# Order in which ScalarE rounds the attention and FFN weights during the first step

A Trainium2 kernel in raw Bass, reviewed for correctness before it was run.

## The reference

~~~python
import numpy as np
import jax
import jax.numpy as jnp
def _softmax(x, axis=-1):
    return jax.nn.softmax(x, axis=axis)
def _gelu(x):
    return jax.nn.gelu(x, approximate=True)
def _silu(x):
    return jax.nn.silu(x)
def _sigmoid(x):
    return jax.nn.sigmoid(x)
def _layernorm(x, axis=-1, eps=1e-05):
    m = jnp.mean(x, axis=axis, keepdims=True)
    v = jnp.var(x, axis=axis, keepdims=True)
    return (x - m) / jnp.sqrt(v + eps)
def _scatter_add(tgt, idx, src, axis=0):
    return tgt.at[idx].add(src)
def _segment_sum(src, seg, n):
    return jax.ops.segment_sum(src, seg, n)
kernel_name = 'mk_vit_tower_d1_tok_img1024_r4_75a554'
def setup_inputs(seed: int=0):
    np.random.seed(seed)
    _w = jnp.asarray
    def _rec_inputs():
        import jax
        import jax.numpy as jnp
        _rk = jax.random.key(seed)
        x = -0.00016672 + 0.999947 * jax.random.normal(jax.random.fold_in(_rk, 1), (64, 3, 224, 224), jnp.float32)
        return x
    x = _rec_inputs()
    def _L0_tok_setup():
        import jax, jax.numpy as jnp
        import numpy as np
        P = 16
        DIM = 256
        CH = 3
        H = W_IMG = 96
        BATCH = 64
        PATCH_DIM = CH * P * P
        def positional_embedding(dim):
            d = dim // 2
            w = jnp.power(10000.0 * jnp.ones(d, dtype=jnp.float32), 2.0 * jnp.arange(d, dtype=jnp.float32) / d)
            sin = jnp.sin(w)
            cos = jnp.cos(w)
            return jnp.stack([sin, cos], axis=1).reshape(-1)
        key = jax.random.key(seed)
        k1, k2, k3 = jax.random.split(key, 3)
        x = jax.random.normal(k1, (BATCH, CH, H, W_IMG), dtype=jnp.float32)
        W = jax.random.normal(k2, (DIM, PATCH_DIM), dtype=jnp.float32) * (1.0 / np.sqrt(PATCH_DIM))
        b = jax.random.normal(k3, (DIM,), dtype=jnp.float32) * 0.02
        return {'x': x, 'W': W, 'b': b}
    _L0_tok_all = _L0_tok_setup()
    _L0_tok_in = {k: v for k, v in _L0_tok_all.items() if k in ('W', 'b')}
    del _L0_tok_all
    def _L0_attn_setup():
        import jax, jax.numpy as jnp
        import numpy as np
        D_MODEL = 256
        SCALE = float(np.sqrt(D_MODEL))
        key = jax.random.key(seed)
        k1, k2, k3 = jax.random.split(key, 3)
        input_data = jax.random.normal(k1, (4, 512, D_MODEL), dtype=jnp.float32)
        qk = jax.random.normal(k2, (D_MODEL, D_MODEL), dtype=jnp.float32) / SCALE
        ov = jax.random.normal(k3, (D_MODEL, D_MODEL), dtype=jnp.float32) / SCALE
        return {'input_data': input_data, 'qk': qk, 'ov': ov}
    _L0_attn_all = _L0_attn_setup()
    _L0_attn_in = {k: v for k, v in _L0_attn_all.items() if k in ('qk', 'ov')}
    del _L0_attn_all
    def _L0_ffn_setup():
        import jax, jax.numpy as jnp
        import numpy as np
        DIM = 256
        def _reference_tuple_inner(x, W_r, W_k, W_v, mu_r, mu_k):
            B, T, C = x.shape
            x_prev = jnp.concatenate([jnp.zeros((B, 1, C), x.dtype), x[:, :-1, :]], axis=1)
            xr = mu_r * x + (1.0 - mu_r) * x_prev
            xk = mu_k * x + (1.0 - mu_k) * x_prev
            r = jax.nn.sigmoid(jnp.einsum('btc,dc->btd', xr, W_r))
            k = jnp.einsum('btc,dc->btd', xk, W_k)
            k_act = jnp.square(jax.nn.relu(k))
            out = r * jnp.einsum('btc,dc->btd', k_act, W_v)
            new_state = x[:, -1, :]
            return (out, new_state)
        key = jax.random.key(seed)
        ks = jax.random.split(key, 6)
        B, T, C = (8, 512, DIM)
        x = jax.random.normal(ks[0], (B, T, C), dtype=jnp.float32)
        s = 1.0 / np.sqrt(C)
        W_r = jax.random.uniform(ks[1], (C, C), jnp.float32, -s, s)
        W_k = jax.random.uniform(ks[2], (C, C), jnp.float32, -s, s)
        W_v = jax.random.uniform(ks[3], (C, C), jnp.float32, -s, s)
        mu_r = jax.random.uniform(ks[4], (C,), jnp.float32)
        mu_k = jax.random.uniform(ks[5], (C,), jnp.float32)
        return {'x': x, 'W_r': W_r, 'W_k': W_k, 'W_v': W_v, 'mu_r': mu_r, 'mu_k': mu_k}
    _L0_ffn_all = _L0_ffn_setup()
    _L0_ffn_in = {k: v for k, v in _L0_ffn_all.items() if k in ('W_r', 'W_k', 'W_v', 'mu_r', 'mu_k')}
    del _L0_ffn_all
    return {'x': x, 'L0_tok_W': _L0_tok_in['W'], 'L0_tok_b': _L0_tok_in['b'], 'L0_attn_qk': _L0_attn_in['qk'], 'L0_attn_ov': _L0_attn_in['ov'], 'L0_ffn_W_r': _L0_ffn_in['W_r'], 'L0_ffn_W_k': _L0_ffn_in['W_k'], 'L0_ffn_W_v': _L0_ffn_in['W_v'], 'L0_ffn_mu_r': _L0_ffn_in['mu_r'], 'L0_ffn_mu_k': _L0_ffn_in['mu_k']}
def reference(x, L0_tok_W, L0_tok_b, L0_attn_qk, L0_attn_ov, L0_ffn_W_r, L0_ffn_W_k, L0_ffn_W_v, L0_ffn_mu_r, L0_ffn_mu_k):
    import jax
    import jax.numpy as jnp
    def _L0_tok_ref(x, W, b):
        import jax, jax.numpy as jnp
        import numpy as np
        P = 16
        DIM = 256
        CH = 3
        H = W_IMG = 96
        BATCH = 64
        PATCH_DIM = CH * P * P
        def positional_embedding(dim):
            d = dim // 2
            w = jnp.power(10000.0 * jnp.ones(d, dtype=jnp.float32), 2.0 * jnp.arange(d, dtype=jnp.float32) / d)
            sin = jnp.sin(w)
            cos = jnp.cos(w)
            return jnp.stack([sin, cos], axis=1).reshape(-1)
        n, c, h_full, w_full = x.shape
        h, w = (h_full // P, w_full // P)
        patches = x.reshape(n, c, h, P, w, P)
        patches = patches.transpose(0, 2, 4, 3, 5, 1)
        patches = patches.reshape(n, h * w, P * P * c)
        y = jnp.einsum('npd,ed->npe', patches, W) + b
        pos = positional_embedding(DIM)
        return y + pos
    def _L0_attn_ref(input_data, qk, ov):
        import jax, jax.numpy as jnp
        import numpy as np
        D_MODEL = 256
        SCALE = float(np.sqrt(D_MODEL))
        S = input_data.shape[1]
        scores = jnp.einsum('bsd,de,bte->bst', input_data, qk, input_data) / SCALE
        causal = jnp.tril(jnp.ones((S, S), dtype=bool))
        scores = jnp.where(causal, scores, -jnp.inf)
        attn = jax.nn.softmax(scores, axis=-1)
        return jnp.einsum('bst,btd,de->bse', attn, input_data, ov)
    def _L0_ffn_ref(x, W_r, W_k, W_v, mu_r, mu_k):
        import jax, jax.numpy as jnp
        import numpy as np
        DIM = 256
        def _reference_tuple_inner(x, W_r, W_k, W_v, mu_r, mu_k):
            B, T, C = x.shape
            x_prev = jnp.concatenate([jnp.zeros((B, 1, C), x.dtype), x[:, :-1, :]], axis=1)
            xr = mu_r * x + (1.0 - mu_r) * x_prev
            xk = mu_k * x + (1.0 - mu_k) * x_prev
            r = jax.nn.sigmoid(jnp.einsum('btc,dc->btd', xr, W_r))
            k = jnp.einsum('btc,dc->btd', xk, W_k)
            k_act = jnp.square(jax.nn.relu(k))
            out = r * jnp.einsum('btc,dc->btd', k_act, W_v)
            new_state = x[:, -1, :]
            return (out, new_state)
        return _reference_tuple_inner(x, W_r, W_k, W_v, mu_r, mu_k)[0]
    h = _L0_tok_ref(x, L0_tok_W, L0_tok_b)
    h = h + _L0_attn_ref(_layernorm(h, axis=-1), L0_attn_qk, L0_attn_ov)
    h = h + _L0_ffn_ref(_layernorm(h, axis=-1), L0_ffn_W_r, L0_ffn_W_k, L0_ffn_W_v, L0_ffn_mu_r, L0_ffn_mu_k)
    return h
_drawn_inputs = setup_inputs
def setup_inputs(seed=0):
    import zlib
    import numpy as np
    out = dict(_drawn_inputs(seed))
    spreads = {}
    factors = {'L0_tok_b': 2.85, 'L0_ffn_W_r': 2.709, 'L0_ffn_mu_r': 8.0}
    for name, (base, spread) in spreads.items():
        noise = np.random.default_rng([zlib.crc32(name.encode()), seed]).standard_normal(out[name].shape)
        drawn = base * np.exp(spread * noise) if base else spread * noise
        out[name] = jnp.asarray(drawn.astype(out[name].dtype))
    for name, factor in factors.items():
        out[name] = (out[name] * factor).astype(out[name].dtype)
    return out
~~~

## The kernel before

This version read memory that it had not written, or went out of bounds:

~~~text
RuntimeError: Attempt to read data for sbuf tensor ovH (id: 25) accessed memory that's uninitialized
~~~

~~~python
from contextlib import ExitStack
import concourse.bass as bass
from concourse import mybir
import numpy as np
F32 = mybir.dt.float32
F32R = mybir.dt.float32r
ALU = mybir.AluOpType
ACT = mybir.ActivationFunctionType
AX = mybir.AxisListType
N, CH, IMG, PS, D = 64, 3, 224, 16, 256
G = IMG // PS
T = G * G
TT = T // 2
PAIR = 2 * T
DC = D // 128
PIXELS = CH * PS * PS
PC = PIXELS // 128
PG = PC // 2
STEPS = N // 2
SCALE = 1.0 / 16.0
EPS = 1e-5
MASKED = -(2.0 ** 126)
UNROLL = 2
PEELED = 5
LOOPED = (STEPS - 2 - PEELED) // UNROLL * UNROLL
LAST = 3
WARM = {(0, "Z"): 40, (1, "X6"): 10, (2, "X6"): 14, (STEPS, "Y5"): 6, (STEPS, "X6"): 8, (STEPS, "X7"): 6,
        (STEPS, "Y2"): 30, (STEPS, "Y4"): 8, (STEPS + 1, "Y5"): 16, (STEPS + 1, "Y3"): 10}
Z_PLAN = {"X1": [], "Y3r": [(0, range(PC))], "X2": [(1, range(3))], "Y2": [], "X4": [(1, range(3, PC))]}
Z_PLANS = {0: {"X1": [(0, range(PC)), (1, (0,))], "Y3r": [], "X2": [(1, (1, 2))], "Y2": [], "X4": [(1, range(3, PC))]},
           1: {"X1": [(0, range(PC))], "Y3r": [(1, (0,))], "X2": [(1, (1, 2))], "Y2": [], "X4": [(1, range(3, PC))]}}
class At:
    def __init__(self, off, base=None):
        self.off, self.base = off, base
    def __add__(self, k):
        return At(self.off + k, self.base)
    def times(self, k, c=0):
        return k * self.off + c if self.base is None else self.base * k + (k * self.off + c)
def due(count):
    return not isinstance(count, int) or count > 0
def live(s):
    if s.base is not None:
        return True, True, True, True, True
    k = s.off
    return k + 1 < STEPS, k < STEPS, 1 <= k <= STEPS, 2 <= k <= STEPS + 1, 3 <= k <= STEPS + 2
def mixes(X, xr, xk):
    return (xr, xk) if X else (xk, xr)
def block_kernel(nc, x, Wp, b, qk, ov, Wr, Wk, Wv, mu_r, mu_k, pos, out):
    with ExitStack() as ctx:
        def sb(name, shape, dt=F32):
            return ctx.enter_context(nc.sbuf_tensor(name, shape, dt))
        def ps(name):
            return ctx.enter_context(nc.psum_tensor(name, [128, 2, 512], F32))
        def sem(name):
            return ctx.enter_context(nc.semaphore(name))
        ident = sb("ident", [128, 128])
        mask_f = sb("mask_f", [TT, 2, TT])
        ident_r = sb("ident_r", [TT, TT], F32R)
        mask_r = sb("mask_r", [TT, 2, TT], F32R)
        minus_half = sb("minus_half", [TT, 4])
        bias = sb("bias", [128, DC])
        pos_s = sb("pos_s", [128, DC])
        mur = sb("mur", [128, DC])
        muk = sb("muk", [128, DC])
        raw_p = sb("raw_p", [128, PC, D])
        WpH, WpL = sb("WpH", [128, PC, D], F32R), sb("WpL", [128, PC, D], F32R)
        raw = [sb(f"raw_{n}", [128, DC, D]) for n in ("qk", "ov", "Wr", "Wk", "Wv")]
        qkH, qkL = sb("qkH", [128, DC, D], F32R), sb("qkL", [128, DC, D], F32R)
        ovH, ovL = sb("ovH", [128, DC, D], F32R), sb("ovL", [128, DC, D], F32R)
        WrH, WrL = sb("WrH", [128, DC, D], F32R), sb("WrL", [128, DC, D], F32R)
        WkH, WkL = sb("WkH", [128, DC, D], F32R), sb("WkL", [128, DC, D], F32R)
        WvH, WvL = sb("WvH", [128, DC, D], F32R), sb("WvL", [128, DC, D], F32R)
        mix_weights = list(zip(raw, (qkH, ovH, WrH, WkH, WvH), (qkL, ovL, WrL, WkL, WvL)))
        pix = [sb(f"pix{k}", [128, PC, PAIR]) for k in range(2)]
        patH, patL = sb("patH", [128, PC, PAIR], F32R), sb("patL", [128, PC, PAIR], F32R)
        hT = sb("hT", [128, DC, PAIR])
        h = [sb(f"h{k}", [TT, 4, D]) for k in range(2)]
        xn = sb("xn", [TT, 4, D])
        xnTH, xnTL = sb("xnTH", [128, DC, PAIR], F32R), sb("xnTL", [128, DC, PAIR], F32R)
        qH, qL = sb("qH", [128, DC, PAIR], F32R), sb("qL", [128, DC, PAIR], F32R)
        VH, VL = sb("VH", [TT, 4, D], F32R), sb("VL", [TT, 4, D], F32R)
        P = sb("P", [TT, 2, 3 * TT])
        PTH, PTL = sb("PTH", [TT, 2, 3 * TT], F32R), sb("PTL", [TT, 2, 3 * TT], F32R)
        h2 = [sb(f"h2_{k}", [TT, 4, D]) for k in range(2)]
        xn2 = sb("xn2", [TT, 4, D])
        x2T = sb("x2T", [128, DC, 2, T + 1])
        dif = sb("dif", [128, DC, PAIR])
        xr, xk = sb("xr", [128, DC, PAIR]), sb("xk", [128, DC, PAIR])
        xrH, xrL = sb("xrH", [128, DC, PAIR], F32R), sb("xrL", [128, DC, PAIR], F32R)
        xkH, xkL = sb("xkH", [128, DC, PAIR], F32R), sb("xkL", [128, DC, PAIR], F32R)
        kk = sb("kk", [128, DC, PAIR])
        kkH, kkL = sb("kkH", [128, DC, PAIR], F32R), sb("kkL", [128, DC, PAIR], F32R)
        gate = sb("gate", [128, DC, PAIR])
        res = [sb(f"res{k}", [TT, 4, D]) for k in range(2)]
        stat = {v: sb(f"stat{v}", [TT, 4, 6]) for v in "XY"}
        mean_gap = {v: sb(f"mean_gap{v}", [TT, 4]) for v in "XY"}
        neg_mean2 = {v: sb(f"neg_mean2{v}", [TT, 4]) for v in "XY"}
        m2_eps = {v: sb(f"m2_eps{v}", [TT, 4]) for v in "XY"}
        var_eps = {v: sb(f"var_eps{v}", [TT, 4]) for v in "XY"}
        neg_mean = {v: sb(f"neg_mean{v}", [TT, 4]) for v in "XY"}
        rstd = {v: sb(f"rstd{v}", [TT, 4]) for v in "XY"}
        shift = {v: sb(f"shift{v}", [TT, 4]) for v in "XY"}
        neg_max = sb("neg_max", [TT, 2, 2])
        exp_bias = sb("exp_bias", [TT, 2, 2])
        row_sum = sb("row_sum", [TT, 2, 2])
        row_inv = sb("row_inv", [TT, 2, 2])
        psX, psW, psY, psZ = ps("psX"), ps("psW"), ps("psY"), ps("psZ")
        s_wp = [sem(f"wp_loaded{g}") for g in range(PG)]
        s_first = [sem(f"first_pair_loaded{g}") for g in range(PG)]
        s_w = [sem(f"weight_loaded{n}") for n in range(5)]
        s_cols = sem("columns_loaded")
        s_z0 = sem("memsets")
        s_const = sem("pool_constants")
        s_round = sem("ident_and_mask_rounded")
        s_zero = sem("x2T_zeroed")
        s_bias = sem("bias_summed")
        s_wph, s_wpl = sem("wp_high"), sem("wp_low")
        s_wh, s_wl = sem("weights_high"), sem("weights_low")
        s_pix = [sem(f"pix_loaded{k}") for k in range(2)]
        s_zh, s_zl = sem("patches_high"), sem("patches_low")
        s_zl_pool = sem("patches_low_by_pool")
        s_zp, s_ze = sem("embed_pe"), sem("embedded")
        s_x1, s_x2, s_x3, s_x4, s_x5, s_x6, s_x7 = (sem(f"x{k}_pe") for k in range(1, 8))
        s_h = sem("h_in_token_layout")
        s_bn = {v: sem(f"bn{v}") for v in "XY"}
        s_parts = {v: sem(f"variance_parts{v}") for v in "XY"}
        s_var = {v: sem(f"var{v}") for v in "XY"}
        s_rstd = {v: sem(f"rstd_done{v}") for v in "XY"}
        s_shift = {v: sem(f"shift_done{v}") for v in "XY"}
        s_norm = {v: sem(f"normed{v}_by_scalar") for v in "XY"}
        s_norm_dve = {v: sem(f"normed{v}_by_vector") for v in "XY"}
        s_x2h, s_x2l = sem("xnT_high"), sem("xnT_low")
        s_x3h, s_x3l = sem("q_high"), sem("q_low")
        s_vh, s_vl = sem("values_high"), sem("values_low")
        s_max, s_ebias, s_exp, s_inv = (
            sem("neg_max_done"), sem("exp_bias_done"), sem("exp_done"), sem("inverse_done"))
        s_pth, s_ptl = sem("expT_high"), sem("expT_low")
        s_h2 = sem("h2_done")
        s_y2, s_y3r, s_y3k, s_y4, s_y5 = (sem(f"y{k}_pe") for k in ("2", "3r", "3k", "4", "5"))
        s_x2T, s_dif = sem("x2T_done"), sem("dif_done")
        s_xr, s_xk = sem("xr_done"), sem("xk_done")
        s_xrh, s_xkh, s_xrl, s_xkl = sem("xr_high"), sem("xk_high"), sem("xr_low"), sem("xk_low")
        s_tanh, s_relu, s_kk, s_kkh, s_kkl = (
            sem("tanh_done"), sem("relu_done"), sem("square_done"), sem("square_high"), sem("square_low"))
        s_gated, s_sum = sem("gated"), sem("result")
        s_out = [sem(f"stored{k}") for k in range(2)]
        block = ctx.enter_context(nc.Block())
        def schedule(eng, prologue, step):
            prologue()
            for s in range(PEELED):
                step(At(s), s)
            with eng.Fori(0, LOOPED, UNROLL) as base:
                for j in range(UNROLL):
                    step(At(PEELED + j, base), PEELED + j)
            for s in range(PEELED + LOOPED, STEPS + LAST):
                step(At(s), s)
        @block.sync
        def _(sp):
            def prologue():
                for g in range(PG):
                    sp.dma_start(pix[0][:, 2 * g:2 * g + 2, :], x[0, :, 2 * g:2 * g + 2, :]).then_inc(s_first[g], 16)
                sp.wait_ge(s_first[PG - 1], 16)
                sp.dma_start(pix[1][:], x[1]).then_inc(s_pix[1], 16)
            def step(s, k):
                Z, X, U, V, W = live(s)
                w = s + -3
                if s.base is not None or s.off + 2 < STEPS:
                    pair = (s + 2).times(1)
                    if s.base is not None:
                        pair = nc.s_assert_within(pair, 0, STEPS - 1, skip_runtime_bounds_check_because=
                                                  "the loop's last step is STEPS - 3")
                    sp.wait_ge(s_zp, s.times(DC, DC))
                    src = x[bass.ds(pair, 1)].rearrange("n p c t -> p (n c) t")
                    sp.dma_start(pix[k % 2][:], src).then_inc(s_pix[k % 2], 16)
                if W:
                    sp.wait_ge(s_sum, w.times(2, 2))
                    dst = out[bass.ds(w.times(1), 1)].rearrange("w t p d -> p (w t) d")
                    sp.dma_start(dst, res[(k - 3) % 2][:]).then_inc(s_out[(k - 3) % 2], 16)
            schedule(sp, prologue, step)
            for k in range(2):
                sp.wait_ge(s_out[k], 16 * (STEPS // 2))
        @block.gpsimd
        def _(pool):
            def prologue():
                pool.memset(ident[:], 0.0).then_inc(s_z0, 1)
                pool.memset(mask_f[:], 0.0).then_inc(s_z0, 1)
                pool.memset(minus_half[:], -0.5).then_inc(s_const, 1)
                pool.wait_ge(s_z0, 2)
                pool.affine_select(out=ident[:], in_=ident[:], compare_op=ALU.not_equal, fill=1.0,
                                   base=0, pattern=[[-1, 128]], channel_multiplier=1).then_inc(s_const, 1)
                pool.affine_select(out=mask_f[:], in_=mask_f[:], compare_op=ALU.is_ge, fill=MASKED,
                                   base=0, pattern=[[0, 2], [-1, TT]], channel_multiplier=1).then_inc(s_const, 1)
                pool.wait_ge(s_const, 3)
                patches_low(At(0), 0)
            def patches_low(z, k):
                pool.wait_ge(s_zh, z.times(PG, 2))
                pool.tensor_tensor(patL[:, 2:4, :], pix[k % 2][:, 2:4, :], patH[:, 2:4, :].bitcast(F32),
                                   ALU.subtract).then_inc(s_zl_pool, 1)
            def rstd_of(v, a):
                pool.wait_ge(s_var[v], a.times(1, 1))
                pool.tensor_tensor(rstd[v][:], var_eps[v][:], minus_half[:], ALU.pow).then_inc(s_rstd[v], 1)
                pool.wait_ge(s_rstd[v], a.times(1, 1))
                pool.wait_ge(s_parts[v], a.times(5, 5))
                pool.tensor_tensor(shift[v][:], neg_mean[v][:], rstd[v][:], ALU.mult).then_inc(s_shift[v], 1)
            def low(c, full, high, o):
                return pool.tensor_tensor(o[:, c, :], full[:, c, :], high[:, c, :].bitcast(F32), ALU.subtract)
            def step(s, k):
                Z, X, U, V, W = live(s)
                u, v, w, z = s + -1, s + -2, s + -3, s + 1
                if Z:
                    patches_low(z, k + 1)
                if X:
                    rstd_of("X", s)
                if U:
                    rstd_of("Y", u)
                if V and X:
                    for c in range(DC):
                        pool.wait_ge(s_kkh, v.times(DC, c + 1))
                        low(c, kk, kkH, kkL).then_inc(s_kkl, 1)
                if U:
                    for c in range(DC):
                        pool.wait_ge(s_xrh, u.times(DC, c + 1))
                        low(c, xr, xrH, xrL).then_inc(s_xrl, 1)
                if U and X:
                    for c in range(DC):
                        pool.wait_ge(s_xkh, u.times(DC, c + 1))
                        low(c, xk, xkH, xkL).then_inc(s_xkl, 1)
            schedule(pool, prologue, step)
        @block.scalar
        def _(act):
            def copy(o, i):
                return act.activation(o, i, ACT.Copy)
            def patches_high(k, g):
                return copy(patH[:, 2 * g:2 * g + 2, :], pix[k % 2][:, 2 * g:2 * g + 2, :])
            def tokens(z, m):
                read = z.times(2)
                if due(read):
                    act.wait_ge(s_x1, read)
                act.wait_ge(s_zp, z.times(DC, m + 1))
                act.activation(hT[:, m, :], psZ[:, m, 0:PAIR], ACT.Identity, bias=bias[:, m:m + 1]).then_inc(s_ze, 1)
            def normed(v, a, src, dst):
                act.wait_ge(s_shift[v], a.times(1, 1))
                for t in (0, 1):
                    act.activation(dst[:, t, :], src[:, t, :], ACT.Identity,
                                   bias=shift[v][:, t:t + 1], scale=rstd[v][:, t:t + 1]).then_inc(s_norm[v], 1)
            def highs(a, s_src, src, dst, s_done):
                for c in range(DC):
                    act.wait_ge(s_src, a.times(DC, c + 1))
                    copy(dst[:, c, :], src[:, c, 0:PAIR]).then_inc(s_done, 1)
            def weight_high(n):
                act.wait_ge(s_w[n], 16)
                copy(mix_weights[n][1][:], mix_weights[n][0][:]).then_inc(s_wh, 1)
            def prologue():
                for g in range(PG):
                    act.dma_start(raw_p[:, 2 * g:2 * g + 2, :], Wp[:, 2 * g:2 * g + 2, :]).then_inc(s_wp[g], 16)
                for dst, src in ((pos_s, pos), (bias, b), (mur, mu_r), (muk, mu_k)):
                    act.dma_start(dst[:], src).then_inc(s_cols, 16)
                act.wait_ge(s_const, 3)
                copy(ident_r[:], ident[0:TT, 0:TT]).then_inc(s_round, 1)
                copy(mask_r[:], mask_f[:]).then_inc(s_round, 1)
                for g in range(PG):
                    act.wait_ge(s_wp[g], 16)
                    copy(WpH[:, 2 * g:2 * g + 2, :], raw_p[:, 2 * g:2 * g + 2, :]).then_inc(s_wph, 1)
                    act.wait_ge(s_first[g], 16)
                    patches_high(0, g).then_inc(s_zh, 1)
                for n, w in enumerate((qk, ov, Wr, Wk, Wv)):
                    act.dma_start(raw[n][:], w).then_inc(s_w[n], 16)
                act.wait_ge(s_bias, 1)
                for m in range(DC):
                    tokens(At(0), m)
                weight_high(0)
            def step(s, k):
                Z, X, U, V, W = live(s)
                u, v, w, z = s + -1, s + -2, s + -3, s + 1
                def patch_group(g):
                    if Z:
                        if g == 0:
                            act.wait_ge(s_pix[(k + 1) % 2], z.times(8, 8 * ((k + 1) % 2)))
                            act.wait_ge(s_zp, z.times(DC))
                        patches_high(k + 1, g).then_inc(s_zh, 1)
                if k in Z_PLANS:
                    for g in range(PG):
                        patch_group(g)
                if U:
                    for i in range(2):
                        act.wait_ge(s_x6, u.times(2, i + 1))
                        copy(PTH[:, i, :], psW[0:TT, i, 0:3 * TT]).then_inc(s_pth, 1)
                if X:
                    read = s.times(4, -4)
                    if due(read):
                        act.wait_ge(s_h2, read)
                    for j in range(2):
                        act.wait_ge(s_x1, s.times(2, j + 1))
                        copy(h[k % 2][:, 2 * j:2 * j + 2, :],
                             psX[0:TT, j, :].rearrange("p (t d) -> p t d", t=2)).then_inc(s_h, 1)
                if k not in Z_PLANS:
                    for g in range(PG):
                        patch_group(g)
                def tanh(bank):
                    for c in range(DC):
                        act.wait_ge(s_y3r, v.times(DC, c + 1))
                        act.activation(gate[:, c, :], bank[:, c, 0:PAIR], ACT.Tanh, scale=0.5).then_inc(s_tanh, 1)
                if V and k != STEPS + 1:
                    tanh(psY)
                if X:
                    normed("X", s, h[k % 2], xn)
                if V:
                    for c in range(DC):
                        act.wait_ge(s_y3k, v.times(DC, c + 1))
                        act.activation(kk[:, c, :], psY[:, c, 0:PAIR], ACT.Relu).then_inc(s_relu, 1)
                if X:
                    highs(s, s_x2, psX, xnTH, s_x2h)
                if V:
                    highs(v, s_kk, kk, kkH, s_kkh)
                if k == STEPS + 1:
                    tanh(psW)
                if U:
                    normed("Y", u, h2[(k - 1) % 2], xn2)
                if Z:
                    tokens(z, 0)
                if X:
                    highs(s, s_x3, psX, qH, s_x3h)
                if k == 0:
                    for n in range(2, 5):
                        weight_high(n)
                if U:
                    mixed = u.times(DC)
                    if due(mixed):
                        act.wait_ge(s_xk, mixed)
                    else:
                        act.wait_ge(s_zero, 1)
                    for c in range(DC):
                        act.wait_ge(s_y2, u.times(DC, c + 1))
                        copy(x2T[:, c, :, 1:T + 1],
                             psY[:, c, 0:PAIR].rearrange("p (i t) -> p i t", i=2)).then_inc(s_x2T, 1)
                if k == 0:
                    weight_high(1)
                if X:
                    for i in range(2):
                        act.wait_ge(s_x5, s.times(2, i + 1))
                        copy(VH[:, 2 * i:2 * i + 2, :],
                             psW[0:TT, i, :].rearrange("p (t d) -> p t d", t=2)).then_inc(s_vh, 1)
                if U:
                    for mix in mixes(X, (s_xr, xr, xrH, s_xrh), (s_xk, xk, xkH, s_xkh)):
                        highs(u, *mix)
                if X:
                    act.wait_ge(s_ebias, s.times(1, 1))
                    for i in range(2):
                        for q in range(2):
                            lo, hi = (0, TT) if q == 0 else (TT, 3 * TT)
                            act.activation(P[:, i, lo:hi], psX[0:TT, i, lo:hi], ACT.Exp,
                                           bias=exp_bias[:, q, i:i + 1], scale=SCALE,
                                           accum_out=row_sum[:, q, i:i + 1]).then_inc(s_exp, 1)
                if Z:
                    tokens(z, 1)
            schedule(act, prologue, step)
        @block.vector
        def _(dve):
            def low(o, full, high):
                return dve.tensor_tensor(o, full, high.bitcast(F32), ALU.subtract)
            def patches_low(k, g):
                two = slice(2 * g, 2 * g + 2)
                return low(patL[:, two, :], pix[k % 2][:, two, :], patH[:, two, :])
            def statistics(v, a, src):
                for t in range(4):
                    if v == "X":
                        dve.wait_ge(s_h, a.times(2, t // 2 + 1))
                    else:
                        dve.wait_ge(s_h2, a.times(4, t + 1))
                    dve.bn_stats(stat[v][:, t, :], src[:, t, :]).then_inc(s_bn[v], 1)
                mean_e, m2_e, mean_o, m2_o = (stat[v][:, :, j] for j in (1, 2, 4, 5))
                dve.wait_ge(s_bn[v], a.times(4, 4))
                dve.tensor_tensor(mean_gap[v][:], mean_e, mean_o, ALU.subtract).then_inc(s_parts[v], 1)
                dve.scalar_tensor_tensor(neg_mean2[v][:], mean_e, -1.0, mean_o, ALU.mult, ALU.subtract
                                         ).then_inc(s_parts[v], 1)
                dve.scalar_tensor_tensor(m2_eps[v][:], m2_e, D * EPS, m2_o, ALU.add, ALU.add
                                         ).then_inc(s_parts[v], 1)
                dve.wait_ge(s_parts[v], a.times(5, 1))
                dve.scalar_tensor_tensor(mean_gap[v][:], mean_gap[v][:], 0.25, mean_gap[v][:], ALU.mult, ALU.mult
                                         ).then_inc(s_parts[v], 1)
                dve.wait_ge(s_parts[v], a.times(5, 2))
                dve.tensor_scalar_mul(neg_mean[v][:], neg_mean2[v][:], 0.5).then_inc(s_parts[v], 1)
                dve.wait_ge(s_parts[v], a.times(5, 4))
                dve.scalar_tensor_tensor(var_eps[v][:], m2_eps[v][:], 1.0 / D, mean_gap[v][:], ALU.mult, ALU.add
                                         ).then_inc(s_var[v], 1)
            def normed(v, a, src, dst):
                dve.wait_ge(s_shift[v], a.times(1, 1))
                for t in (2, 3):
                    dve.tensor_scalar(dst[:, t, :], src[:, t, :], rstd[v][:, t:t + 1], shift[v][:, t:t + 1],
                                      ALU.mult, ALU.add).then_inc(s_norm_dve[v], 1)
            def lows(a, s_high, src, high, dst, s_done):
                for c in range(DC):
                    dve.wait_ge(s_high, a.times(DC, c + 1))
                    low(dst[:, c, :], src[:, c, 0:PAIR], high[:, c, :]).then_inc(s_done, 1)
            def weight_low(n):
                dve.wait_ge(s_wh, n + 1)
                full, high, lo = mix_weights[n]
                low(lo[:], full[:], high[:]).then_inc(s_wl, 1)
            def prologue():
                dve.memset(x2T[:, :, :, 0:1], 0.0).then_inc(s_zero, 1)
                for g in range(PG):
                    two = slice(2 * g, 2 * g + 2)
                    dve.wait_ge(s_wph, g + 1)
                    low(WpL[:, two, :], raw_p[:, two, :], WpH[:, two, :]).then_inc(s_wpl, 1)
                    if g != 1:
                        dve.wait_ge(s_zh, g + 1)
                        patches_low(0, g).then_inc(s_zl, 1)
                dve.wait_ge(s_cols, 16 * 4)
                dve.tensor_tensor(bias[:], bias[:], pos_s[:], ALU.add).then_inc(s_bias, 1)
                weight_low(0)
            def step(s, k):
                Z, X, U, V, W = live(s)
                u, v, w, z = s + -1, s + -2, s + -3, s + 1
                def gated():
                    for c in range(DC):
                        if k == STEPS + 1:
                            dve.wait_ge(s_tanh, v.times(DC, c + 1))
                        dve.wait_ge(s_y4, v.times(DC, c + 1))
                        dve.scalar_tensor_tensor(gate[:, c, :], gate[:, c, :], 1.0, psY[:, c, 0:PAIR],
                                                 ALU.add, ALU.mult).then_inc(s_gated, 1)
                def patch_group(g):
                    if Z:
                        dve.wait_ge(s_zh, z.times(PG, g + 1))
                        patches_low(k + 1, g).then_inc(s_zl, 1)
                if k in Z_PLANS:
                    patch_group(0)
                    patch_group(2)
                if U:
                    for i in range(2):
                        dve.wait_ge(s_pth, u.times(2, i + 1))
                        low(PTL[:, i, :], psW[0:TT, i, 0:3 * TT], PTH[:, i, :]).then_inc(s_ptl, 1)
                if W:
                    stored = w.times(8, -8 * ((k - 3) % 2))
                    if due(stored):
                        dve.wait_ge(s_out[(k - 3) % 2], stored)
                    for j in range(2):
                        two = slice(2 * j, 2 * j + 2)
                        dve.wait_ge(s_y5, w.times(2, j + 1))
                        dve.scalar_tensor_tensor(res[(k - 3) % 2][:, two, :],
                                                 psY[0:TT, j, :].rearrange("p (t d) -> p t d", t=2), 0.5,
                                                 h2[(k - 3) % 2][:, two, :], ALU.mult, ALU.add).then_inc(s_sum, 1)
                if k not in Z_PLANS:
                    patch_group(0)
                    patch_group(2)
                if X:
                    statistics("X", s, h[k % 2])
                if X:
                    normed("X", s, h[k % 2], xn)
                if U:
                    read = u.times(2, -2)
                    if due(read):
                        dve.wait_ge(s_sum, read)
                    if due(u.times(4)):
                        dve.wait_ge(s_h2, u.times(4))
                    dve.wait_ge(s_exp, u.times(4, 4))
                    dve.reciprocal(row_inv[:], row_sum[:]).then_inc(s_inv, 1)
                    dve.wait_ge(s_inv, u.times(1, 1))
                    for t in range(4):
                        i, q = t // 2, t % 2
                        dve.wait_ge(s_x7, u.times(2, i + 1))
                        dve.scalar_tensor_tensor(h2[(k - 1) % 2][:, t, :], psW[0:TT, i, q * D:(q + 1) * D],
                                                 row_inv[:, q, i:i + 1], h[(k - 1) % 2][:, t, :],
                                                 ALU.mult, ALU.add).then_inc(s_h2, 1)
                    statistics("Y", u, h2[(k - 1) % 2])
                if X and not Z:
                    lows(s, s_x2h, psX, xnTH, xnTL, s_x2l)
                if V:
                    for c in range(DC):
                        dve.wait_ge(s_relu, v.times(DC, c + 1))
                        dve.tensor_tensor(kk[:, c, :], psY[:, c, 0:PAIR], kk[:, c, :], ALU.mult).then_inc(s_kk, 1)
                if V and not X:
                    for c in range(DC):
                        dve.wait_ge(s_kkh, v.times(DC, c + 1))
                        low(kkL[:, c, :], kk[:, c, :], kkH[:, c, :]).then_inc(s_kkl, 1)
                if X and Z:
                    lows(s, s_x2h, psX, xnTH, xnTL, s_x2l)
                if U:
                    normed("Y", u, h2[(k - 1) % 2], xn2)
                if X:
                    lows(s, s_x3h, psX, qH, qL, s_x3l)
                if k == 0:
                    for n in range(1, 5):
                        weight_low(n)
                def mixed(c, mu, o):
                    return dve.scalar_tensor_tensor(o[:, c, :].rearrange("p (i t) -> p i t", i=2),
                                                    dif[:, c, :].rearrange("p (i t) -> p i t", i=2),
                                                    mu[:, c:c + 1], x2T[:, c, :, 0:T], ALU.mult, ALU.add)
                if U:
                    if due(u.times(DC)):
                        dve.wait_ge(s_xk, u.times(DC))
                    for c in range(DC):
                        dve.wait_ge(s_x2T, u.times(DC, c + 1))
                        dve.tensor_tensor(dif[:, c, :].rearrange("p (i t) -> p i t", i=2),
                                          x2T[:, c, :, 1:T + 1], x2T[:, c, :, 0:T], ALU.subtract).then_inc(s_dif, 1)
                    if due(u.times(DC)):
                        dve.wait_ge(s_xrl, u.times(DC))
                        dve.wait_ge(s_xkl, u.times(DC))
                    for mu, o, s_done in mixes(X, (mur, xr, s_xr), (muk, xk, s_xk)):
                        for c in range(DC):
                            dve.wait_ge(s_dif, u.times(DC, c + 1))
                            mixed(c, mu, o).then_inc(s_done, 1)
                if U and not X:
                    for c in range(DC):
                        dve.wait_ge(s_xkh, u.times(DC, c + 1))
                        low(xkL[:, c, :], xk[:, c, :], xkH[:, c, :]).then_inc(s_xkl, 1)
                if X:
                    for i in range(2):
                        two = slice(2 * i, 2 * i + 2)
                        dve.wait_ge(s_vh, s.times(2, i + 1))
                        low(VL[:, two, :], psW[0:TT, i, :].rearrange("p (t d) -> p t d", t=2), VH[:, two, :]
                            ).then_inc(s_vl, 1)
                if X:
                    dve.wait_ge(s_x4, s.times(2, 2))
                    for q in range(2):
                        lo, hi = (0, TT) if q == 0 else (TT, 3 * TT)
                        dve.tensor_reduce(neg_max[:, q, :], psX[0:TT, :, lo:hi], axis=AX.X, op=ALU.max,
                                          negate=True).then_inc(s_max, 1)
                    dve.wait_ge(s_max, s.times(2, 2))
                    dve.tensor_scalar_mul(exp_bias[:], neg_max[:], SCALE).then_inc(s_ebias, 1)
                if X and not Z:
                    gated()
                if V and Z or V and not X:
                    gated()
            schedule(dve, prologue, step)
        @block.tensor
        def _(pe):
            def three_pass(o, left, right, first=True, last=True):
                (lh, ll), (rh, rl) = left, right
                pe.matmul(o, lh, rh, start=first, stop=False)
                pe.matmul(o, lh, rl, start=False, stop=False)
                return pe.matmul(o, ll, rh, start=False, stop=last)
            def to_d(a, o, weights, data, s_ready, s_done):
                (wh, wl), (dh, dl) = weights, data
                for m in range(DC):
                    e = slice(m * 128, (m + 1) * 128)
                    for c in range(DC):
                        if m == 0:
                            pe.wait_ge(s_ready, a.times(DC, c + 1))
                        mm = three_pass(o[:, m, 0:PAIR], (wh[:, c, e], wl[:, c, e]), (dh[:, c, :], dl[:, c, :]),
                                        c == 0, c == DC - 1)
                    mm.then_inc(s_done, 1)
            def to_tokens(a, o, weights, data, s_ready, s_done):
                (wh, wl), (dh, dl) = weights, data
                for t in range(4):
                    ts = slice(t * TT, (t + 1) * TT)
                    for c in range(DC):
                        if t == 0:
                            pe.wait_ge(s_ready, a.times(DC, c + 1))
                        mm = three_pass(o[0:TT, t // 2, (t % 2) * D:(t % 2 + 1) * D], (dh[:, c, ts], dl[:, c, ts]),
                                        (wh[:, c, :], wl[:, c, :]), c == 0, c == DC - 1)
                    if t % 2 == 1:
                        mm.then_inc(s_done, 1)
            def turned(o, src, s_done):
                for c in range(DC):
                    for t in range(4):
                        mm = pe.transpose(o[:, c, t * TT:(t + 1) * TT], src[:, t, c * 128:(c + 1) * 128],
                                          ident[0:TT, 0:TT])
                    mm.then_inc(s_done, 1)
            def turned_back(o, src, s_done):
                for t in range(4):
                    for c in range(DC):
                        mm = pe.transpose(o[0:TT, t // 2, (t % 2) * D + c * 128:(t % 2) * D + (c + 1) * 128],
                                          src[:, c, t * TT:(t + 1) * TT], ident[:])
                    if t % 2 == 1:
                        mm.then_inc(s_done, 1)
            def embed(z, m, chunks):
                e = slice(m * 128, (m + 1) * 128)
                for c in chunks:
                    if c == 0:
                        left = z.times(DC, m - 1)
                        if due(left):
                            pe.wait_ge(s_ze, left)
                    if m == 0 and c in (0, 4):
                        pe.wait_ge(s_zl, z.times(2, c // 4 + 1))
                    if m == 0 and c == 2:
                        pe.wait_ge(s_zl_pool, z.times(1, 1))
                    mm = three_pass(psZ[:, m, 0:PAIR], (WpH[:, c, e], WpL[:, c, e]),
                                    (patH[:, c, :], patL[:, c, :]), c == 0, c == PC - 1)
                    if c == PC - 1:
                        mm.then_inc(s_zp, 1)
            def keep_warm(k, phase):
                bank = psW if 0 < k < STEPS else psZ
                for _ in range(WARM.get((k, phase), 0)):
                    pe.transpose(bank[:, 0, 0:128], ident[:], ident[:])
            def prologue():
                pe.wait_ge(s_const, 3)
                keep_warm(0, "Z")
                for g in range(PG):
                    pe.wait_ge(s_wpl, g + 1)
                    for m in range(DC):
                        embed(At(0), m, (2 * g, 2 * g + 1))
            def step(s, k):
                Z, X, U, V, W = live(s)
                u, v, w, z = s + -1, s + -2, s + -3, s + 1
                def embeds_after(phase):
                    if Z:
                        for m, chunks in Z_PLANS.get(k, Z_PLAN)[phase]:
                            embed(z, m, chunks)
                def y5():
                    pe.wait_ge(s_gated, w.times(DC, DC))
                    turned_back(psY, gate, s_y5)
                if W and not X:
                    keep_warm(k, "Y5")
                    y5()
                if U:
                    pe.wait_ge(s_vl, u.times(2, 2))
                    keep_warm(k, "X6")
                    for i in range(2):
                        pe.wait_ge(s_exp, u.times(4, 2 * i + 2))
                        for j in range(3):
                            mm = pe.transpose(psW[0:TT, i, j * TT:(j + 1) * TT], P[:, i, j * TT:(j + 1) * TT],
                                              ident[0:TT, 0:TT])
                        mm.then_inc(s_x6, 1)
                if X:
                    pe.wait_ge(s_ze, s.times(DC, DC))
                    if due(s.times(4)):
                        pe.wait_ge(s_exp, s.times(4))
                    turned_back(psX, hT, s_x1)
                embeds_after("X1")
                if W and X:
                    y5()
                if k == 1:
                    pe.wait_ge(s_wl, 5)
                if U:
                    keep_warm(k, "X7")
                    pe.wait_ge(s_ptl, u.times(2, 2))
                    for i in range(2):
                        for q in range(2):
                            for j in range(q + 1):
                                b = slice((q + j) * TT, (q + j + 1) * TT)
                                mm = three_pass(psW[0:TT, i, q * D:(q + 1) * D], (PTH[:, i, b], PTL[:, i, b]),
                                                (VH[:, 2 * i + j, :], VL[:, 2 * i + j, :]), j == 0, j == q)
                        mm.then_inc(s_x7, 1)
                if V and k != STEPS + 1:
                    if due(v.times(2)):
                        pe.wait_ge(s_sum, v.times(2))
                    to_d(v, psY, (WrH, WrL), (xrH, xrL), s_xrl, s_y3r)
                embeds_after("Y3r")
                if V:
                    keep_warm(k, "Y3")
                    if k != STEPS + 1:
                        pe.wait_ge(s_tanh, v.times(2, 2))
                    else:
                        pe.wait_ge(s_sum, v.times(2))
                    to_d(v, psY, (WkH, WkL), (xkH, xkL), s_xkl, s_y3k)
                if k == STEPS + 1:
                    pe.wait_ge(s_h2, 4 * STEPS)
                    to_d(v, psW, (WrH, WrL), (xrH, xrL), s_xrl, s_y3r)
                if X:
                    pe.wait_ge(s_norm["X"], s.times(2, 2))
                    pe.wait_ge(s_norm_dve["X"], s.times(2, 2))
                    turned(psX, xn, s_x2)
                embeds_after("X2")
                if X:
                    if k == 0:
                        pe.wait_ge(s_wl, 1)
                    to_d(s, psX, (qkH, qkL), (xnTH, xnTL), s_x2l, s_x3)
                if U:
                    keep_warm(k, "Y2")
                    pe.wait_ge(s_norm["Y"], u.times(2, 2))
                    pe.wait_ge(s_norm_dve["Y"], u.times(2, 2))
                    if V:
                        pe.wait_ge(s_kk, v.times(2, 2))
                    turned(psY, xn2, s_y2)
                embeds_after("Y2")
                if X:
                    if k == 0:
                        pe.wait_ge(s_wl, 2)
                    if U:
                        pe.wait_ge(s_h2, u.times(4, 4))
                    to_tokens(s, psW, (ovH, ovL), (xnTH, xnTL), s_x2l, s_x5)
                if X:
                    if k == 0:
                        pe.wait_ge(s_round, 2)
                    pe.wait_ge(s_x3l, s.times(DC, DC))
                    for i in range(2):
                        for q in range(2):
                            qs = slice(i * T + q * TT, i * T + (q + 1) * TT)
                            ks = slice(i * T, i * T + (q + 1) * TT)
                            o = psX[0:TT, i, (0 if q == 0 else TT):(TT if q == 0 else 3 * TT)]
                            for c in range(DC):
                                three_pass(o, (qH[:, c, qs], qL[:, c, qs]), (xnTH[:, c, ks], xnTL[:, c, ks]),
                                           q == 0 and c == 0, False)
                        last_keys = psX[0:TT, i, 0:4 * TT].rearrange("p (q t) -> p q t", q=2)[:, :, 0:TT]
                        pe.matmul(last_keys, ident_r[:], mask_r[:], start=False, stop=True).then_inc(s_x4, 1)
                embeds_after("X4")
                if V:
                    keep_warm(k, "Y4")
                    if U:
                        pe.wait_ge(s_x2T, u.times(DC, DC))
                    to_d(v, psY, (WvH, WvL), (kkH, kkL), s_kkl, s_y4)
            schedule(pe, prologue, step)
def position_columns():
    d = D // 2
    e = np.float32(2.0) * np.arange(d, dtype=np.float32) / np.float32(d)
    w = np.power(10000.0, e.astype(np.float64)).astype(np.float32).astype(np.float64)
    pos = np.stack([np.sin(w), np.cos(w)], axis=1).reshape(-1).astype(np.float32)
    return np.ascontiguousarray(pos.reshape(DC, 128).T)
def patches_of(x):
    p = x.reshape(STEPS, 2, CH, G, PS, G, PS).transpose(0, 2, 4, 6, 1, 3, 5).reshape(STEPS, PC, 128, PAIR)
    return np.ascontiguousarray(p.transpose(0, 2, 1, 3))
def chunked(w):
    return np.ascontiguousarray(w.reshape(-1, 128, w.shape[1]).transpose(1, 0, 2))
_INS = ["x", "L0_tok_W", "L0_tok_b", "L0_attn_qk", "L0_attn_ov", "L0_ffn_W_r", "L0_ffn_W_k", "L0_ffn_W_v",
        "L0_ffn_mu_r", "L0_ffn_mu_k"]
def kernel(**inputs):
    import concourse.bacc as bacc
    from concourse.bass_utils import run_bass_kernel_spmd
    nc = bacc.Bacc("TRN2", target_bir_lowering=False, num_devices=1)
    arrays = {f"in_{name}": np.asarray(inputs[name]) for name in _INS}
    arrays["in_x"] = patches_of(arrays["in_x"])
    w = arrays["in_L0_tok_W"].reshape(D, PS, PS, CH).transpose(3, 1, 2, 0).reshape(PIXELS, D)
    arrays["in_L0_tok_W"] = chunked(w)
    for name in ("L0_attn_qk", "L0_attn_ov"):
        arrays[f"in_{name}"] = chunked(arrays[f"in_{name}"])
    for name in ("L0_ffn_W_r", "L0_ffn_W_k", "L0_ffn_W_v"):
        arrays[f"in_{name}"] = chunked(arrays[f"in_{name}"].T)
    for name in ("L0_tok_b", "L0_ffn_mu_r", "L0_ffn_mu_k"):
        arrays[f"in_{name}"] = np.ascontiguousarray(arrays[f"in_{name}"].reshape(DC, 128).T)
    arrays["in_pos"] = position_columns()
    args = [nc.dram_tensor(n, a.shape, mybir.dt.from_np(a.dtype), kind="ExternalInput").ap()
            for n, a in arrays.items()]
    args.append(nc.dram_tensor("out", (STEPS, 4, TT, D), F32, kind="ExternalOutput").ap())
    block_kernel(nc, *args)
    r = run_bass_kernel_spmd(nc, [arrays], core_ids=[0])
    return r.results[0]["out"].reshape(N, T, D)
~~~

## The change

The kernel runs a ViT block (patch embedding, causal attention, gated FFN) over 32 image pairs as a hand-synchronised pipeline, splitting each fp32 operand into a high and a low fp32r part for three-pass matmuls. The five square weights are rounded by ScalarE and their remainders are formed by VectorE, with one counting semaphore for each stage. This version rounds `ov`, `Wr`, `Wk` and `Wv` in index order in one loop of step 0. The count in `s_wh` then names the same weight on both engines, and `ovH` is ready before VectorE subtracts it.

~~~diff
--- before.py
+++ after.py
@@ -320,9 +320,9 @@
                     tokens(z, 0)
                 if X:
                     highs(s, s_x3, psX, qH, s_x3h)
                 if k == 0:
-                    for n in range(2, 5):
+                    for n in range(1, 5):
                         weight_high(n)
                 if U:
                     mixed = u.times(DC)
                     if due(mixed):
@@ -332,10 +332,8 @@
                     for c in range(DC):
                         act.wait_ge(s_y2, u.times(DC, c + 1))
                         copy(x2T[:, c, :, 1:T + 1],
                              psY[:, c, 0:PAIR].rearrange("p (i t) -> p i t", i=2)).then_inc(s_x2T, 1)
-                if k == 0:
-                    weight_high(1)
                 if X:
                     for i in range(2):
                         act.wait_ge(s_x5, s.times(2, i + 1))
                         copy(VH[:, 2 * i:2 * i + 2, :],
~~~

## The check

The check is the build for the chip, then a run in the instruction-level simulator with its race detector on. The run must end, and the outputs must be finite and agree with the reference within bounds. The ways it can end:

A. it passes
B. a data race: two accesses to the same memory (SBUF, PSUM or DRAM) that nothing orders, a PSUM bank conflict among them
C. a semaphore race: a wait that different increments can meet, or an increment or clear that is not ordered with a wait and can change what the wait sees
D. deadlock or hang: instructions wait on each other for ever, whether the build finds the cycle, the simulator stops, or the run times out
E. NaN or inf turns up in an output or on the way
F. wrong values: finite, but they differ from the reference by more than the check allows
G. a read of memory that was never written or still holds another tile's data, or an access out of bounds
H. the build refuses the kernel: no space, an operand or instruction that the hardware rules do not allow, or a check of the builder such as low-precision accumulation
I. the chip stops the program with an error

## The review, before the run

**Weight counters, the changed area.** ScalarE rounds weight 0 in its prologue, then 1, 2, 3, 4 in `for n in range(1, 5)`. So `s_wh` reaches n+1 exactly when `weight_high(n)` is done. VectorE's `dve.wait_ge(s_wh, n + 1)` now guards the right tensor. Before, the second increment came from `WrH`, so `weight_low(1)` read an unwritten `ovH`. `s_wl` rises in the same order. PE waits for 1 before qk, 2 before ov and 5 at `k == 1`, one step before `WrH` is first used. Each rounding waits on its own load, `s_w[n]`.

**Deadlock in step 0.** ScalarE reaches the loop after `highs(s, s_x3, ...)`, which needs only qk. VectorE reaches `weight_low(1)` after `lows(s, s_x3h, ...)`. PE then passes `s_wl` 2 and issues X5, which releases the `VH` copies. Nothing that ScalarE awaits before the loop depends on ov.

**psX.** The chain is X1, the h copy, normed, X2, X3, scores, exp. X1 of the next step waits `s_exp` ≥ 4s. X3 overwrites bank 0 only after `s_x2l` reaches 2s+1, when both readers have left that bank. Scores wait for both `s_x3l` counts. Only the first score matmul of each bank has start set, so the q=1 columns find cleared bits and overwrite.

**psW.** X6 waits `s_vl`, X7 waits `s_ptl`, and X5 waits `s_h2` ≥ 4u+4. The warm-up transposes at steps 1 and 2 come after the `s_vl` wait.

**psY.** y5 waits `s_gated`, y3r waits `s_sum`, y3k waits `s_tanh`, Y2 waits `s_kk`, and Y4 waits `s_x2T`. At step 2 there is no `s_sum` wait, but `s_xrl` descends from `s_dif` and `s_x2T`.

**psZ.** Embeds wait `s_ze` ≥ 2z−1 and 2z. The late warm-up transposes start at step 32, after PE has waited for `s_ze` 64.

**Patches.** `s_pix` targets are 16 for z=1, 16 for z=2 and 32 for z=3. These match the loads, because pair 0 uses `s_first`. A reload waits `s_zp` ≥ 2s+2.

**Double buffers.** `h` waits `s_h2` ≥ 4s−4, `h2` waits `s_sum` ≥ 2u−2, and `res` waits 8w−8(w%2), which is 16·floor(w/2). Each store semaphore ends at 256, as the final waits require.

**Loop.** `LOOPED` is 24, so the loop covers steps 5 to 28 and the tail covers 29 to 34. The base is even, so buffer parity holds.

**Tail.** At step 32 VectorE takes over `kkL` and `xkL` from Pool. Pool's last counts are 60 and 62, and both are ordered before VectorE's increments through PE waits; VectorE also waits `s_xkl` 62 itself. At step 33 y3r uses psW after `s_h2` 128, and `gated()` waits `s_tanh`. `s_gated` still rises by two on every live v, including step 31.

**Same-engine reads.** The variance chain waits on `s_bn` and on `s_parts` at 5a+1, +2 and +4. Pool waits 5a+5 and `s_rstd`. `row_inv` waits on `s_inv`, and its reuse waits `s_h2` ≥ 4u.

**Space, reads and numerics.** SBUF comes to about 191 KiB decimal per partition, within the roughly 208 KiB the Trainium skill's SBUF page gives as usable, and PSUM uses all eight banks. Column 0 of `x2T` is zeroed, and VectorE sees that through `s_zero` and `s_x2T`. The mask −2^126 is finite and every row keeps a live key. The tanh form of sigmoid is balanced by the 0.5 in the result.

Least trust goes to everything after `weight_low(1)`. The previous run stopped there, so exp, the FFN and the tail were not exercised by it. The large-argument position sines also depend on the host power rounding as the reference does.

Chances: A 0.88, B 0.03, C 0.015, D 0.02, E 0.01, F 0.02, G 0.015, H 0.005, I 0.005.

Forecast: A.

## The result

The version passed the check.

## Why

**The weight counters.** The earlier try decides this place. It stopped on a read of `ovH`, which had never been written. There ScalarE rounded weight 0, then 2, 3, 4, and only later called `weight_high(1)`. `s_wh` therefore reached 2 when `WrH` was done, while VectorE's `dve.wait_ge(s_wh, n + 1)` with n = 1 took 2 to mean `ovH`. VectorE's `low` is the first reader of `ovH`, since PE waits for `s_wl` 2 before its `ov` product.

With `for n in range(1, 5)` after `weight_high(0)`, `s_wh` = n + 1 is reached exactly when `weight_high(n)` ends. VectorE adds to `s_wl` in the same order, so PE's `pe.wait_ge(s_wl, 2)` really means that `ovL` exists.

Two slips nearby would break it (not run). If VectorE's loop were reordered to 2, 3, 4, 1 to match the old ScalarE order, `s_wl` 2 would stand for `WrL`, and PE would read an unwritten `ovL`. If the new loop were moved below `act.wait_ge(s_x5, s.times(2, i + 1))`, the step would deadlock. ScalarE would wait for PE's X5, PE for `s_wl` 2, and VectorE for `s_wh` 2, which only ScalarE raises.

**No new cycle in step 0.** Before the loop ScalarE awaits `s_x3`, which of the five square weights needs only `qk`, and `s_zp` for the second pair's tokens. PE computes those tokens' half of the embedding straight after X1. Inside the loop it awaits only the load semaphores `s_w[n]`, whose DMAs it issued in its own prologue.

**PSUM reuse in psX and psW.** X1 of a step follows `pe.wait_ge(s_exp, s.times(4))`, so the previous scores have been read. X5 follows `pe.wait_ge(s_h2, u.times(4, 4))`, so the attention result has left psW. The second wait repeats an order that PE already has: Y2 stands before X5 and waits for `s_norm["Y"]`, and that normalisation descends from statistics that wait for the same `s_h2` counts.

**Scores in one bank.** Among the score matmuls of a bank, only the first pass with `q == 0 and c == 0` sets start. The q = 1 columns find their bits clear and overwrite. By the Trainium skill's PSUM page, a second start would clear the bits of the finished q = 0 scores. On a chip, the mask matmul, which covers both blocks, would then replace those scores with the mask instead of adding to them (not run).

**The hand-over in the tail.** At step 32 VectorE takes over the `kkL` and `xkL` remainders from Pool. Pool's last count on `s_kkl` is 60, and VectorE has seen it through `s_y4` in `gated()` of step 31. Pool's last count on `s_xkl` is 62, and VectorE waits for it with `dve.wait_ge(s_xkl, u.times(DC))`. Without such an order, increments of two engines could meet one wait.

**What stays open.** The pass shows all these orders working together. Apart from the weight order, which the earlier version got wrong, no run leaves one of them out, so which of the rest are strictly needed can only be read from the code. How far the outputs stay inside the bounds is not shown.

## On a chip

The pass says nothing of the kernel's speed on a chip, and no chip run is shown. The Trainium skill's VectorE page reports stale same-engine reads on silicon where no semaphore stands between writer and reader; the code places waits such as `dve.wait_ge(s_parts[v], a.times(5, 4))` there, but how closely the simulator models that hazard or fp32r rounding is not shown.

## The review in hindsight

The forecast was right. The step that decided it was matching each value of `s_wh` to a particular weight: "`s_wh` reaches n+1 exactly when `weight_high(n)` is done", followed by the check that nothing ScalarE awaits before the loop depends on `ov`. The first explains the earlier error and the second rules out having exchanged it for a deadlock.

The review also saw that the earlier run could not vouch for the later stages, and it worked through the tail with counts (60 and 62) instead of leaning on the fixed line.

One small flaw: "about 191 KiB decimal" mixes units. The declared SBUF tensors add up to about 191,100 bytes per partition, which is some 187 KiB. The conclusion that they fit is unaffected.

## What to carry to other kernels

When one counting semaphore stands for a list of items, write down which item each count means on the producer and on every consumer; a reordering on one engine alone changes that meaning without changing the total. When a producer is moved to repair such an order, list what its engine waits for ahead of the new place, and check that none of it depends on the item. After a run that stopped early, trace the stages behind the stop afresh, because that run has not tested them.
